# A change to a kernel

A Trainium2 kernel in raw Bass for eight cores. Each change is traced through the code before it is run; then its result is given, and at the end why.

## The inputs

From the reference program:

~~~python
kernel_name = 'mk_seq_postln_d1_jaxref_r8_e93d8a'
~~~

The reference program's inputs, by name, type and shape, before any split over the cores:

~~~text
L0_attn_x: float32 [2, 2048, 128]
L0_attn_W_in: float32 [128, 512]
L0_attn_conv_w: float32 [256, 1, 4]
L0_attn_conv_b: float32 [256]
L0_attn_W_x: float32 [256, 33]
L0_attn_A_log: float32 [256, 16]
L0_attn_D_param: float32 [256]
L0_attn_dt_bias: float32 [256]
L0_attn_W_out: float32 [256, 128]
L0_ffn_w_gate: float32 [352, 128]
L0_ffn_w_up: float32 [352, 128]
L0_ffn_w_down: float32 [128, 352]
~~~

## The kernel

This version passes the check below. Parts that the changes do not touch are left out, as marked.

~~~python
from contextlib import ExitStack
import concourse.bass as bass
from concourse import mybir
F32 = mybir.dt.float32
BF16 = mybir.dt.bfloat16
ALU = mybir.AluOpType
ACT = mybir.ActivationFunctionType
AX_X = mybir.AxisListType.X
P = 128
DM = 128
NH = 2
DI = NH * P
NS = 16
NTAP = 4
HALO = NTAP - 1
FI = 352
FJ = -(-FI // P)
FP = FJ * P
QB = 16
# ... lines 20 to 26 left out
T = 512
N_PRE_T = 3 * T
LEN = (T, 2 * T, T)
N_PRE = len(LEN) - 1
SEG = N_PRE
OFF = tuple(sum(LEN[:c]) for c in range(N_PRE + 1))
PIECES = tuple(n // T for n in LEN)
ALL_T = sum(LEN)
TT = T // P
GROUPS = tuple((t, t + 1) for t in range(TT))
Q_FIRST = tuple(lo * FI // QB for lo, _ in GROUPS)
VEC_STATES = ((0, 2, 5, 7, 9, 12, 14), (1, 3, 7, 10, 14))
# ... lines 39 to 58 left out
AT_TURN = 14
FFN_ORDER = (0, 1, 2, 0, 0, 3, 0, 1, 0, 1, 0, 1, 0, 2, 0, 2, 1, 2, 0, 1, 0, 1, 1, 2, 3, 2, 3, 2, 3, 2, 1, 3,
             1, 3, 3, 3, 2, 0, 2, 3, 0, 3, 0, 0, 0, 1, 1, 0, 1, 0, 2, 1, 2, 1, 3, 2, 3, 1, 2, 1, 2, 3, 3, 3,
             2, 2, 3, 3, 0, 1, 0, 1, 2, 2, 3, 3, 2, 3)
N_WEIGHT = 8
N_WIDE = N_WEIGHT // 2
N_BROW = 2
N_CROW = 3
# ... lines 67 to 73 stand in the diff
ROWS = N_SPLIT * 2 * NS
LOOK = 2
LAG = 2
WARM_UP = 12
WARM_FIR = 14
WARM_X = (16, 0, 0, 0)
WARM_H = (4, 2, 2, 0)
QSTEPS = 8
Q_ABS = 5
PACK = {}
for _name, _width in (("conv_b", NH), ("taps", NH * NTAP), ("dt_bias", NH), ("D", NH), ("valid", N_PRE_T // T), ("A_log", NH * NS),
                      ("W_x", NH * (2 * NS + 1)), ("eye", P), ("pick", 2 * NS)):
    PACK[_name] = (sum(w for _, w in PACK.values()), _width)
PACK_COLS = sum(w for _, w in PACK.values())
def is_vec(c, s):
    return s in VEC_STATES[c]
def drives(c, s, half=NH - 1):
    done = sum(t < s + (half == NH - 1) for t in VEC_STATES[c]) * PIECES[c]
    return sum(len(VEC_STATES[b]) * PIECES[b] for b in range(c)) + done + (half < NH - 1)
def weighed(c, s, half=NH - 1):
    done = sum(t not in VEC_STATES[c] for t in range(s + (half == NH - 1))) * PIECES[c]
    return sum((NS - len(VEC_STATES[b])) * PIECES[b] for b in range(c)) + done + (half < NH - 1)
# ... lines 96 to 102 stand in the diff
    return max(((b, t) for b in range(N_PRE) for t in VEC_STATES[b] if (b, t) < (c, s)), default=None)
def mamba_ffn_program(nc, x_pre, x_seg, x_rows, pack, taps, w_in_d, w_out_d, w_ffn, out):
    ctx = ExitStack()
    with ctx:
        def sb(name, shape, dt=F32):
            return ctx.enter_context(nc.sbuf_tensor(name, shape, dt))
        def bank(name):
            return ctx.enter_context(nc.psum_tensor(name, [P, T], F32))
        def sem(name):
            return ctx.enter_context(nc.semaphore(name))
        packed = sb("packed", [P, PACK_COLS])
        def param(name, *shape):
            at, width = PACK[name]
            t = packed[:, at:at + width]
            return t.rearrange("p (h n) -> p h n", h=NH) if shape else t
        conv_bias, dt_b, d_skip, valid, ident, pick = (param(n) for n in ("conv_b", "dt_bias", "D", "valid", "eye", "pick"))
# ... lines 119 to 130 left out
        minus_half = sb("minus_half", [P, TT])
        eps = sb("eps", [P, TT])
# ... lines 133 to 136 left out
        pick_row = sb("pick_row", [ROWS, 2 * NS], BF16)
        neg_eye = sb("neg_eye", [(N_SPLIT - 1) * 2 * NS, 2 * NS], BF16)
        bc_rest = sb("bc_rest", [4 * NS, T])
        bc_parts = sb("bc_parts", [ROWS, ALL_T], BF16)
        dt = sb("dt", [P, NH, ALL_T])
        u = sb("u", [P, NH, ALL_T])
        lag = sb("lag", [P, NH, 1 + N_PRE_T])
        weight = sb("weight", [P, N_WEIGHT, NH * T])
# ... lines 145 to 150 stand in the diff
        stats = sb("stats", [P, 2, TT, 6])
        mean_var = sb("mean_var", [P, 2, TT, 2])
        rstd = sb("rstd", [P, 2, TT])
        shift = sb("shift", [P, 2, TT])
        x1 = sb("x1", [P, TT, DM])
        x1_q = sb("x1_q", [P, TT, DM])
        x1_qt = sb("x1_qt", [P, T])
        gate = sb("gate", [P, TT, FI])
        hid = sb("hid", [P, TT, FI])
        w_raw = gate[:, :, :].rearrange("p t f -> p (t f)")[:, 0:WCOLS]
        w_quant = hid[:, :, :].rearrange("p t f -> p (t f)")[:, 0:3 * FP]
        hid_q = sb("hid_q", [P, TT, FP])
        hid_qt = sb("hid_qt", [P, FJ, T])
        out_rows = sb("out_rows", [P, TT, DM])
        q_scale = sb("q_scale", [P, TT * FI // QB])
        q_inv = sb("q_inv", [P, TT * FI // QB])
        q_n = sb("q_n", [P, TT * FI])
        q_m = sb("q_m", [P, WCOLS])
        x_scale = sb("x_scale", [P, TT, DM // QB])
        x_mid = sb("x_mid", [P, TT, DM])
        def tokens(c, piece=None):
            if piece is None:
                return slice(OFF[c], OFF[c] + LEN[c])
            return slice(OFF[c] + piece * T, OFF[c] + (piece + 1) * T)
# ... lines 175 to 178 left out
        def c_row_at(s):
            return xc[:, 0, s % N_CROW * T:(s % N_CROW + 1) * T]
        def weight_at(c, s, half):
            if PIECES[c] == 2:
                return weight[:, s % N_WIDE * 2 + half]
            return weight[:, s % N_WEIGHT, half * T:(half + 1) * T]
        kd_banks = ctx.enter_context(nc.psum_tensor("kd_banks", [P, 4, T], F32))
        row_banks = ctx.enter_context(nc.psum_tensor("row_banks", [P, 4, T], F32))
        def wide(banks, first):
            return banks[:, first:first + 2].rearrange("p b t -> p (b t)")
        d_banks = kd_banks[:, 2:4]
        d_bank = [kd_banks[:, 2 + half] for half in range(NH)]
        b_bank = [row_banks[:, i] for i in range(4)]
        k_bank = [kd_banks[:, i] for i in range(2)]
        conv_bank = [k_bank, [wide(kd_banks, 0), wide(kd_banks, 2)], k_bank]
        fir_bank = [wide(kd_banks, 2), wide(kd_banks, 0)]
        r_bank = [k_bank[0], wide(kd_banks, 0), k_bank[0]]
        bc_bank = [k_bank[1], wide(kd_banks, 2), k_bank[1]]
        zero_bank = [b_bank[3], wide(kd_banks, 0)]
        drive_banks = [row_banks[:, 2:4], kd_banks[:, 2:4]]
        drive_wide = wide(kd_banks, 2)
        def piece_of(bank, piece):
# ... lines 201 to 209 stand in the diff
            return banks[:, first * n * P:(first + 1) * n * P]
        out_at = [tile_at(banks[0], g) for g, banks in enumerate(first_banks)]
        x_m_at = [tile_at(banks[0], g, 2) for g, banks in enumerate(first_banks)]
        turn_x_at = [tile_at(banks[0], g, 3) for g, banks in enumerate(first_banks)]
        gate_at = [[bank[:, 0:FI] for bank in banks] for banks in first_banks]
        up_at = [[bank[:, 0:FI] for bank in banks] for banks in second_banks]
        down_at = [tile_at(banks[0], g) for g, banks in enumerate(second_banks)]
        turn_h_at = [banks[0][:, 0:FP] for banks in first_banks]
        h_m_at = [banks[0][:, 0:FI] for banks in second_banks]
# ... lines 219 to 251 left out
        bc_ready = sem("bc_ready")
        v_ready = sem("v_ready")
        sp_exp = sem("sp_exp")
        sp_ln = sem("sp_ln")
        dt_ready = sem("dt_ready")
        lag_ready = sem("lag_ready")
        u_ready = sem("u_ready")
        b_rep = sem("b_rep")
        drive_done = sem("drive_done")
        w_ready = sem("w_ready")
# ... lines 262 to 267 stand in the diff
        b_row_ready = sem("b_row_ready")
        pdrive_ready = sem("pdrive_ready")
        c_ready = sem("c_ready")
        h_ready = sem("h_ready")
        prod_ready = sem("prod_ready")
        v_prod_ready = sem("v_prod_ready")
        summed = sem("summed")
        y_ready = sem("y_ready")
        out_done = sem("out_done")
        bn = [[sem(f"bn{i}_{p}") for p in range(len(GROUPS))] for i in range(2)]
        mv = [[sem(f"mv{i}_{p}") for p in range(len(GROUPS))] for i in range(2)]
        var = [[sem(f"var{i}_{p}") for p in range(len(GROUPS))] for i in range(2)]
        shift_ready = [[sem(f"shift_ready{i}_{p}") for p in range(len(GROUPS))] for i in range(2)]
        rstd_ready = [[sem(f"rstd_ready{i}_{p}") for p in range(len(GROUPS))] for i in range(2)]
        normed = [[sem(f"normed{i}_{p}") for p in range(len(GROUPS))] for i in range(2)]
# ... lines 283 to 298 stand in the diff
        @block.sync
        def _(sp):
            first = T + HALO
            sp.dma_start(pre_t[:, 0:first], x_pre[:, 0:first]).then_inc(first_loaded, 16)
            for half in reversed(range(NH)):
                at = slice(half * P, (half + 1) * P)
                sp.dma_start(taps_bc[:, at, :], taps[:, at, :].broadcast_to([P, P, NTAP])).then_inc(taps_loaded[half], 16)
                if half == 1:
                    sp.dma_start(pre_t[:, first:], x_pre[:, first:]).then_inc(pre_loaded, 16)
# ... lines 308 to 312 left out
            for (lo, hi), last_norm in zip(GROUPS, normed[1]):
# ... lines 314 to 316 left out
            sp.wait_ge(stored, 16 * len(GROUPS))
        @block.tensor
        def _(pe):
            mm, turn = nc.tensor.matmul, nc.tensor.transpose
            def conv(c, half, piece, taps):
                if piece == 0 and taps[0] == 0:
                    if c == 1 and half == 0:
                        pe.wait_ge(dt_ready, NH)
                        pe.wait_ge(bc_ready, 1)
# ... lines 326 to 330 left out
                    if c == SEG:
                        pe.wait_ge(x_loaded, 32)
                        pe.wait_ge(lag_ready, N_PRE * NH)
                for tap in taps:
                    if c == SEG:
                        moving = seg_t[:, tap:tap + T]
                    else:
                        first = OFF[c] + piece * T + HALO - tap
                        moving = pre_t[:, first:first + T]
                    last = mm(piece_of(conv_bank[c][half], piece), w_conv[:, tap, half * P:(half + 1) * P], moving,
                              start=tap == 0, stop=tap == NTAP - 1)
                if taps[-1] + 1 == NTAP and piece + 1 == PIECES[c]:
                    last.then_inc(conv_done[half], 1)
            def project(half):
                bank = fir_bank[half]
                mm(bank[:, 0:T], w_in[:, half * P:(half + 1) * P], pre_t[:, 0:T], start=True, stop=True)
                mm(bank[:, T:T + HALO], w_in[:, half * P:(half + 1) * P], pre_t[:, T:T + HALO],
                   start=True, stop=True).then_inc(projected, 1)
            def z(half):
                pe.wait_ge(acc_done, sums(*last_vec(1, AT_Z + 1)))
                mm(d_bank[half], w_in[:, DI + half * P:DI + (half + 1) * P], seg_t[:, HALO:HALO + T],
                   start=True, stop=True).then_inc(z_done, 1)
            def r(c, piece):
# ... lines 354 to 356 left out
                for half in range(NH):
                    last = mm(piece_of(r_bank[c], piece), w_x[:, half, 2 * NS:2 * NS + 1].broadcast_to([P, P]),
                              xc[:, half, tokens(c, piece)], start=half == 0, stop=half == NH - 1)
                last.then_inc(r_done, 1)
            def bc(c, piece):
# ... lines 362 to 364 left out
                for half in range(NH):
                    by = w_x[:, half, 0:2 * NS] if c == SEG else w_valid[:, OFF[c] // T + piece, half]
                    last = mm(piece_of(bc_bank[c], piece)[0:2 * NS], by, xc[:, half, tokens(c, piece)],
                              start=half == 0, stop=half == NH - 1)
                last.then_inc(bc_done, 1)
            def less(c, part):
# ... lines 371 to 374 left out
                for piece in range(PIECES[c]):
                    last = mm(piece_of(bc_bank[c], piece)[0:2 * NS], neg_eye[taken, :], bc_parts[taken, tokens(c, piece)],
                              start=False, stop=True, skip_group_check=True)
                last.then_inc(rest_done, 1)
            def row_read(c, s):
                if is_vec(c, s):
                    pe.wait_ge(drive_done, drives(c, s))
                else:
                    pe.wait_ge(acc_done, sums(c, s))
            def stay_warm(bank, products):
                last = None
                for _ in range(products):
                    last = mm(bank, zeros[:, 0:P], zeros[:, 0:bank.shape[-1]], start=True, stop=True)
                return last
            def zero_r():
                pe.wait_ge(dt_ready, 2 * NH)
                for piece in range(PIECES[1]):
                    last = stay_warm(piece_of(zero_bank[1], piece), 1)
                last.then_inc(d_zeroed, 1)
            def row(c, s):
                if s == 0:
                    pe.wait_ge(bc_ready, c + 1)
                if (c, s) == (0, 0):
                    pe.wait_ge(pick_ready, 1)
                if s >= N_BROW:
                    row_read(c, s - N_BROW)
                if (c, s) == (1, 0):
                    pe.wait_ge(acc_done, sums(*last_vec(1, 0)))
                if (c, s) == (1, 1):
                    row_read(0, NS - 2)
                    row_read(0, NS - 1)
                for piece in range(PIECES[c]):
# ... lines 407 to 418 stand in the diff
                    last = turn(k_bank[n % 2][:, j * P:(j + 1) * P],
                                w_quant[:, (n * FJ + j) * P:(n * FJ + j + 1) * P], ident)
                last.then_inc(w_turned, 1)
            pe.wait_ge(zeros_ready, 1)
            stay_warm(zero_bank[0], WARM_UP).then_inc(d_zeroed, 1)
            pe.wait_ge(first_loaded, 16)
            pe.wait_ge(w_loaded, 16)
            for half in range(NH):
                project(half)
            stay_warm(b_bank[0], WARM_FIR)
# ... lines 429 to 431 left out
            for s in range(N_BROW):
                row(0, s)
            conv(1, 1, 1, range(NTAP))
            for s in range(NS):
                if s + N_BROW < NS:
                    row(0, s + N_BROW)
# ... lines 438 to 450 left out
            for s in range(NS):
                if s + N_BROW < NS:
                    row(1, s + N_BROW)
                if s == AT_SEG_TAPS: conv(SEG, 0, 0, range(0, 2))
                if s == AT_SEG_TAPS + 1: conv(SEG, 0, 0, range(2, 4))
                if s == AT_SEG_TAPS + 2: conv(SEG, 1, 0, range(0, 2))
                if s == AT_SEG_TAPS + 3: conv(SEG, 1, 0, range(2, 4))
                if s == AT_Z:
                    z(0)
                    z(1)
                if s == AT_R[1]: r(SEG, 0)
# ... lines 462 to 482 stand in the diff
                for half in range(NH):
                    mm(y_bank[half][:, :], skip_diag[:, half], xc[:, half, tokens(SEG)], start=True, stop=False)
            def add(s, half):
                if (s, half) in V_PROD:
                    pe.wait_ge(v_prod_ready, V_PROD.index((s, half)) + 1)
                else:
                    pe.wait_ge(prod_ready, NH * s + half + 1)
                mm(y_bank[half][:, :], ident, prod_at(s, half), start=False,
                   stop=s == NS - 1).then_inc(summed, 1)
            def out_proj(g):
                pe.wait_ge(y_ready, g + 1)
                pe.wait_ge(h_ready, NH * NS)
                pe.wait_ge(c_ready, NS)
                mm(out_at[g], ident, x_res[:, g], start=True, stop=False)
                for half in range(NH):
                    last = mm(out_at[g], y_gated[:, half, g * P:(g + 1) * P], w_out[:, half], start=False,
                              stop=half == NH - 1)
                last.then_inc(out_done, 1)
            def turn_qx(g):
                lo, hi = GROUPS[g]
# ... lines 503 to 520 stand in the diff
                       start=True, stop=True).then_inc(up_done, 1)
            def add_x1(g):
                pe.wait_ge(normed[0][g], 1)
                mm(down_at[g], ident, x1[:, g], start=True, stop=False)
            def turn_qh(g):
# ... lines 526 to 545 stand in the diff
            for s in range(NS - LAG, NS):
                for half in range(NH):
                    add(s, half)
            pe.wait_ge(res_loaded, 16)
            for g in range(len(GROUPS)):
                out_proj(g)
            pe.wait_ge(y_ready, len(GROUPS))
            stay_warm(second_banks[-1][-1][:, :], WARM_X[0])
# ... lines 554 to 565 left out
            for g in range(len(GROUPS)):
                pe.wait_ge(hid_ready[g], 1)
                stay_warm(turn_h_at[g], WARM_H[g])
# ... lines 569 to 579 left out
        def _(act):
            fn = nc.scalar.activation
# ... lines 582 to 586 left out
            def negative_a():
                fn(a_neg[:, :, :], a_log, ACT.Exp).then_inc(a_done, 1)
                act.wait_ge(a_done, 1)
                nc.scalar.mul(a_neg[:, :, :], a_neg[:, :, :], -1.0).then_inc(a_done, 1)
            def first_tap(half):
                act.wait_ge(loaded, 16)
                act.wait_ge(projected, half + 1)
                fn(xc[:, half, tokens(0)], fir_bank[half][:, HALO:HALO + T], ACT.Identity,
                   scale=fir_taps[:, half, 0:1]).then_inc(fir[half], 1)
            def silu_first(half):
                act.wait_ge(fir[half], NTAP)
                x = xc[:, half, tokens(0)]
                fn(x, x, ACT.Silu, bias=conv_bias[:, half:half + 1]).then_inc(xc_ready, 1)
            def silu_x(c, half):
                act.wait_ge(conv_done[half], c)
                fn(xc[:, half, tokens(c)], conv_bank[c][half], ACT.Silu, bias=conv_bias[:, half:half + 1]).then_inc(xc_ready, 1)
            def silu_of_z(half):
                act.wait_ge(z_done, half + 1)
                fn(silu_z[:, half], d_bank[half], ACT.Silu).then_inc(z_ready, 1)
            def take_bc(c, part):
                if part == 0:
                    act.wait_ge(bc_done, sum(PIECES[0:c + 1]))
                else:
# ... lines 610 to 615 stand in the diff
                fn(e, e, ACT.Exp).then_inc(sp_exp, 1)
            def log_of(c, half):
                act.wait_ge(sp_exp, c * NH + half + 1)
                e = dt[:, half, tokens(c)]
                fn(e, e, ACT.Ln, bias=1.0).then_inc(sp_ln, 1)
            def log_exp(c):
                exp_of(c, 0)
                exp_of(c, 1)
                log_of(c, 0)
                log_of(c, 1)
            def weights(c, s):
# ... lines 627 to 632 left out
                for half in range(NH):
                    if s == 0:
                        act.wait_ge(lag_ready, c * NH + half + 1)
                    fn(weight_at(c, s, half), lag[:, half, tokens(c)], ACT.Exp,
                       scale=a_neg[:, half, s:s + 1]).then_inc(w_ready, 1)
            def keep_weights(n):
                act.wait_ge(w_turned, n + 1)
                to = (gate_t[:, :], up_t[:, :], down_t[:, :, :].rearrange("p j d -> p (j d)"))[n]
                nc.scalar.copy(to, k_bank[n % 2][:, 0:FP]).then_inc(w_kept, 1)
# ... lines 642 to 646 left out
            nc.scalar.copy(pick_row[:, :], pick[0:ROWS, :]).then_inc(pick_ready, 1)
# ... lines 648 to 651 left out
            nc.scalar.copy(bc_parts[2 * NS:4 * NS, tokens(0)], bc_rest[2 * NS:4 * NS, 0:LEN[0]]).then_inc(bc_mid, 1)
            log_of(0, 1)
            act.wait_ge(wq, WQ_ABS - 1)
            fn(q_m[:, 0:WCOLS], q_n[:, 0:WCOLS], ACT.Abs, scale=MAGIC).then_inc(wq, 1)
            act.wait_ge(a_done, 2)
            for c in range(N_PRE):
                for s in range(NS):
                    weights(c, s)
                    n = c + 1
                    if s == AT_SILU[c]:
                        silu_x(n, 0)
                        silu_x(n, 1)
                        if n == SEG:
                            silu_of_z(0)
                            silu_of_z(1)
# ... lines 667 to 672 stand in the diff
            def seg_step(s):
                if s == 0:
                    act.wait_ge(dt_ready, (SEG + 1) * NH)
                if s < N_WEIGHT:
                    act.wait_ge(acc_done, sums(N_PRE - 1, NS - N_WIDE + s // 2))
                else:
                    act.wait_ge(h_ready, NH * (s - N_WEIGHT + 1))
# ... lines 680 to 699 stand in the diff
                if which == 0:
                    act.wait_ge(centred[g], 1)
                rows, to = ((out_at, x1), (down_at, out_rows))[which]
                fn(to[:, g], rows[g], ACT.Identity, bias=shift[:, which, g:g + 1],
                   scale=rstd[:, which, g:g + 1]).then_inc(normed[which][g], 1)
            def magnitude(q, n, to):
                act.wait_ge(q, Q_ABS - 1)
                fn(to, n, ACT.Abs, scale=MAGIC).then_inc(q, 1)
            def abs_x(g):
                at = slice(Q_FIRST[g] * QB, Q_FIRST[g] * QB + DM)
                magnitude(qx[g], q_n[:, at], x_m_at[g])
            def abs_h(g):
# ... lines 712 to 738 stand in the diff
            abs_x(0)
            norm_apply(1, 0)
            abs_x(1)
            keep_qx(0)
            norm_apply(2, 0)
            abs_x(2)
            silu_gate(0)
            norm_apply(3, 0)
# ... lines 747 to 763 left out
        def quantise(engine, ops, step, q, src, width, dst, first, magnitude, by):
            blocks = width // QB
            n_ = q_n[:, first * QB:(first + blocks) * QB]
            scale, inv = (t[:, first:first + blocks] for t in (q_scale, q_inv))
            def spread(t):
                return t.unsqueeze(2).broadcast_to([P, blocks, QB])
# ... lines 770 to 773 left out
            if step == 1:
                ops.tensor_reduce(scale, by_block(src), AX_X, ALU.max, apply_absolute_value=True).then_inc(q, 1)
            if step == 2:
                ops.tensor_scalar(scale, scale, 1.0 / 6.0, 1e-12, ALU.mult, ALU.max).then_inc(q, 1)
            if step == 3:
                ops.reciprocal(inv, scale).then_inc(q, 1)
# ... lines 780 to 788 left out
        def quantise_hid(engine, ops, g, step):
            if step == 1:
                engine.wait_ge(hid_ready[g], 1)
            first = Q_FIRST[g]
            quantise(engine, ops, step, qh[g], hid[:, g], FI,
                     hid_q[:, g, 0:FI].rearrange("p (b k) -> p b k", k=QB), first, h_m_at[g],
                     q_scale[:, first:first + FI // QB])
# ... lines 796 to 804 left out
        def by_weight_block(t):
            return t[:, 0:WCOLS // QB].unsqueeze(2).broadcast_to([P, WCOLS // QB, QB])
        @block.vector
        def _(vec):
            V = nc.vector
            def clamp(c):
                vec.wait_ge(r_done, sum(PIECES[0:c + 1]))
                for half in range(NH):
                    V.tensor_scalar(dt[:, half, tokens(c)], r_bank[c], dt_b[:, half:half + 1], LOGIT_MAX,
                                    ALU.add, ALU.min).then_inc(v_ready, 1)
            def softplus(c, half):
                vec.wait_ge(sp_ln, c * NH + half + 1)
                V.scalar_tensor_tensor(dt[:, half, tokens(c)], r_bank[c], dt_b[:, half:half + 1],
                                       dt[:, half, tokens(c)], ALU.add, ALU.max).then_inc(dt_ready, 1)
            def run_lag(c, half):
# ... lines 820 to 825 left out
                V.tensor_tensor_scan(lag[:, half, 1 + OFF[c]:1 + OFF[c] + LEN[c]], zero_bank[c],
                                     dt[:, half, tokens(c)], lag[:, half, OFF[c]:OFF[c] + 1],
                                     ALU.max, ALU.add).then_inc(lag_ready, 1)
            def drive_step(c, s, half):
                if half == 0:
                    vec.wait_ge(b_rep, c * NS + s + 1)
                    vec.wait_ge(u_ready, c + 1)
                    if (c, s) == (0, VEC_STATES[0][0]):
                        vec.wait_ge(lag_ready, NH)
                    elif (c, s) == (1, VEC_STATES[1][0]):
                        vec.wait_ge(bc_ready, 2)
# ... lines 837 to 840 left out
                if PIECES[c] == 1:
                    row = row_bank(c, s).unsqueeze(1).broadcast_to([P, NH, T])
                    V.tensor_tensor(drive_banks[c], u[:, :, tokens(c)], row, ALU.mult).then_inc(drive_done, 1)
                else:
                    if half == 1:
                        vec.wait_ge(acc_done, sums(c, s, 0))
                    V.tensor_tensor(drive_wide, u[:, half, tokens(c)], row_bank(c, s),
                                    ALU.mult).then_inc(drive_done, 1)
            def sum_half(c, s, half):
# ... lines 850 to 857 left out
                w = weight_at(c, s, half)
                V.scalar_tensor_tensor(w, w, 1.0, by, ALU.mult, ALU.mult,
                                       accum_out=acc[:, c, half, s:s + 1]).then_inc(acc_done, 1)
            def first_state():
                vec.wait_ge(acc_done, NH * NS * N_PRE)
                V.tensor_tensor(h0[:, :, :], acc[:, 0], acc[:, 1], ALU.add).then_inc(h0_step, 1)
            def seg_drive_step(s, half):
# ... lines 865 to 874 stand in the diff
                    vec.wait_ge(h0_step, 1)
                if s >= N_H:
                    vec.wait_ge(prod_ready, NH * (s - N_H) + half + 1)
                vec.wait_ge(w_ready, sums(SEG, s, half))
# ... lines 879 to 884 stand in the diff
                V.tensor_tensor_scan(h_at(s, half), w, drive,
                                     h0[:, half, s:s + 1], ALU.mult, ALU.add).then_inc(h_ready, 1)
            def weigh_h(s, half):
                vec.wait_ge(c_ready, s + 1)
                vec.wait_ge(h_ready, NH * s + half + 1)
                vec.wait_ge(summed, NH * (s - N_PROD + 1))
                V.tensor_tensor(prod_at(s, half), h_at(s, half), c_row_at(s), ALU.mult).then_inc(v_prod_ready, 1)
            def gate_y(g):
                vec.wait_ge(summed, NH * NS)
                vec.wait_ge(z_ready, NH)
                at = slice(GROUPS[g][0] * P, GROUPS[g][1] * P)
                V.tensor_tensor(y_gated[:, :, at], y_banks[:, :, at], silu_z[:, :, at], ALU.mult).then_inc(y_ready, 1)
            def norm_stats(g, which):
# ... lines 898 to 904 stand in the diff
                for t in range(*GROUPS[g]):
                    last = V.bn_aggr(mean_var[:, which, t], stats[:, which, t])
                last.then_inc(mv[which][g], 1)
            def centre(g):
                vec.wait_ge(mv[0][g], 1)
                V.tensor_scalar(x_mid[:, g], out_at[g], mean_var[:, 0, g, 0:1], None, ALU.subtract).then_inc(centred[g], 1)
            def norm_apply_last(g):
                vec.wait_ge(rstd_ready[1][g], 1)
                V.tensor_scalar(out_rows[:, g], down_at[g], mean_var[:, 1, g, 0:1], rstd[:, 1, g:g + 1],
                                ALU.subtract, ALU.mult).then_inc(normed[1][g], 1)
            def hidden(g, t):
                vec.wait_ge(up_done, t + 1)
                vec.wait_ge(gate_ready[t], 1)
                V.tensor_tensor(hid[:, t], gate[:, t], up_at[g][t - GROUPS[g][0]], ALU.mult).then_inc(hid_ready[t], 1)
            def ffn_step(g, step):
# ... lines 920 to 923 left out
                if 4 <= step < 8: quantise_x1(vec, V, g, step - 3)
                if 8 <= step < 10: quantise_x1(vec, V, g, step - 2)
                if step == 10: hidden(g, g)
                if 11 <= step < 15: quantise_hid(vec, V, g, step - 10)
                if 15 <= step < 17: quantise_hid(vec, V, g, step - 9)
# ... lines 929 to 931 left out
            V.memset(lag[:, :, 0:1], 0.0).then_inc(lag0_ready, 1)
            vec.wait_ge(loaded, 16)
            for half in range(NH):
                vec.wait_ge(projected, half + 1)
                x = xc[:, half, tokens(0)]
                for tap in range(NTAP):
                    moved = fir_bank[half][:, HALO - tap:HALO - tap + T]
                    by = fir_taps[:, half, tap:tap + 1]
                    if tap > 0:
                        vec.wait_ge(fir[half], tap)
                        V.scalar_tensor_tensor(x, moved, by, x, ALU.mult, ALU.add).then_inc(fir[half], 1)
                    elif half == 0:
                        V.tensor_scalar(x, moved, by, None, ALU.mult).then_inc(fir[half], 1)
# ... lines 945 to 947 left out
            V.tensor_reduce(w_scale, weight_blocks(w_raw), AX_X, ALU.max, apply_absolute_value=True).then_inc(wq, 1)
            vec.wait_ge(wq, 1)
            V.tensor_scalar(w_scale, w_scale, 1.0 / 6.0, 1e-12, ALU.mult, ALU.max).then_inc(wq, 1)
            vec.wait_ge(wq, 2)
            V.reciprocal(w_inv, w_scale).then_inc(wq, 1)
            vec.wait_ge(wq, 3)
            V.tensor_scalar(w_inv, w_inv, SHRINK, None, ALU.mult).then_inc(wq, 1)
            clamp(0)
            high, mid, low = (bc_parts[n * 2 * NS:(n + 1) * 2 * NS, tokens(0)] for n in range(N_SPLIT))
            rest = bc_rest[2 * NS:4 * NS, 0:LEN[0]]
            vec.wait_ge(bc_done, 1)
            V.tensor_copy(high, k_bank[1][0:2 * NS, 0:LEN[0]]).then_inc(bc_part, 1)
            vec.wait_ge(bc_part, 1)
            V.tensor_tensor(rest, k_bank[1][0:2 * NS, 0:LEN[0]], high, ALU.subtract).then_inc(bc_high, 1)
            softplus(0, 0)
            vec.wait_ge(bc_mid, 1)
            V.tensor_tensor(low, rest, mid, ALU.subtract).then_inc(bc_ready, 1)
# ... lines 965 to 980 left out
            for s in range(NS):
# ... lines 982 to 984 left out
                elif s + 1 < NS and is_vec(1, s + 1):
                    drive_step(1, s + 1, 0)
                sum_half(1, s, 1)
                if s == AT_CLAMP[1]: clamp(SEG)
                if s == AT_SOFTPLUS[1]:
                    softplus(SEG, 0)
                    softplus(SEG, 1)
            for half in range(NH):
                seg_drive_step(0, half)
            first_state()
# ... lines 995 to 1001 stand in the diff
                weigh_h(s, half)
            reached = [0] * len(GROUPS)
            for g in FFN_ORDER:
                ffn_step(g, reached[g])
                reached[g] += 1
        @block.gpsimd
        def _(pool):
            G = nc.gpsimd
# ... lines 1010 to 1014 left out
            def dt_times_x(c):
                pool.wait_ge(dt_ready, (c + 1) * NH)
                pool.wait_ge(xc_ready, (c + 1) * NH)
                to, step, x = (t[:, :, tokens(c)] for t in (u, dt, xc))
                G.tensor_tensor(to, step, x, ALU.mult).then_inc(u_ready, 1)
# ... lines 1020 to 1025 left out
            def round_weights(done):
                pool.wait_ge(wq, done)
# ... lines 1028 to 1032 left out
            def weigh_u(c, s):
                pool.wait_ge(u_ready, c + 1)
                if PIECES[c] == 1:
                    pool.wait_ge(w_ready, sums(c, s))
                    w = weight[:, s % N_WEIGHT].rearrange("p (h t) -> p h t", h=NH)
                    G.tensor_tensor(w, w, u[:, :, tokens(c)], ALU.mult).then_inc(z_weighted, 1)
                    return
                for half in range(NH):
                    pool.wait_ge(w_ready, sums(c, s, half))
                    w = weight_at(c, s, half)
                    G.tensor_tensor(w, w, u[:, half, tokens(c)], ALU.mult).then_inc(z_weighted, 1)
            def weigh_h(s, half):
                pool.wait_ge(c_ready, s + 1)
                pool.wait_ge(h_ready, NH * s + half + 1)
                if s >= N_PROD:
                    pool.wait_ge(summed, NH * (s - N_PROD) + half + 1)
                G.tensor_tensor(prod_at(s, half), h_at(s, half), c_row_at(s), ALU.mult).then_inc(prod_ready, 1)
            def drive_own(s):
                n = pool_drives(s)
                pool.wait_ge(u_ready, SEG + 1)
                pool.wait_ge(b_row_ready, n)
                if n > 2:
                    pool.wait_ge(h_ready, NH * (POOL_DRIVES[n - 3] + 1))
                row = b_row[:, (n - 1) % 2].unsqueeze(1).broadcast_to([P, NH, T])
                G.tensor_tensor(pool_drive[:, n % 2], u[:, :, tokens(SEG)], row, ALU.mult).then_inc(pdrive_ready, 1)
            def inverse_deviation(g, which):
                lo, hi = GROUPS[g]
# ... lines 1060 to 1070 left out
            for n in range(N_PRE_T // T):
                last = G.tensor_scalar(w_valid[:, n], w_x[:, :, 0:2 * NS], valid[:, n:n + 1], None, ALU.mult)
            last.then_inc(w_valid_ready, 1)
            for half in reversed(range(NH)):
                pool.wait_ge(w_loaded, 16)
                pool.wait_ge(taps_loaded[half], 16)
                at = slice(half * P, (half + 1) * P)
                for tap in range(NTAP):
                    last = G.tensor_tensor(w_conv[:, tap, at], w_in[:, at], taps_bc[:, at, tap], ALU.mult)
                last.then_inc(wc_ready, 1)
            for half in range(NH):
                last = G.tensor_scalar(skip_diag[:, half], ident, d_skip[:, half:half + 1], None, ALU.mult)
            last.then_inc(skip_ready, 1)
# ... lines 1084 to 1086 left out
            for c in range(N_PRE):
# ... lines 1088 to 1095 left out
            if 1 in POOL_DRIVES: drive_own(1)
            for s in range(NS):
                if s + DRIVE_EARLY in POOL_DRIVES:
# ... lines 1099 to 1119 left out
            for g in range(len(GROUPS)):
                quantise_hid(pool, G, g, QSTEPS)
            for g in range(len(GROUPS)):
# ... lines 1123 to 1173 left out
~~~

## The check

Each version is built for the chip and then run in the instruction-level simulator with its race detector on. The run must end, and the outputs must be finite and agree with the reference within bounds. A version can fail by a data race, a semaphore race, a deadlock, NaN or inf, wrong values, a read of memory that it has not written, or a refusal by the build. The simulator fills memory that was never written with NaN and refuses most reads of bytes that still belong to an earlier tile.

## Change 1, to the kernel above

~~~diff
--- before.py
+++ after.py
@@ -67,7 +67,11 @@
 N_PROD = 3
 N_H = 3
 V_PROD = ((NS - 1, 1),)
-POOL_DRIVES = (2, 5, 9, 14)
+POOL_DRIVES = (4, 8, 12)
+TURN_DRIVES = (3, 5, 7, 9, 11, 13, 15)
+TURN_EARLY = 2
+AT_TURN_B = 13
+AT_KEEP_B = 15
 DRIVE_EARLY = 2
 B_EARLY = 2
 N_SPLIT = 3
@@ -96,7 +100,11 @@
 def sums(c, s, half=NH - 1):
     return NH * (c * NS + s) + half + 1
 def seg_drives(s, half=NH - 1):
-    return NH * sum(t not in POOL_DRIVES for t in range(s)) + (half + 1) * (s not in POOL_DRIVES)
+    return NH * sum(in_place(t) for t in range(s)) + (half + 1) * in_place(s)
+def in_place(s):
+    return s not in POOL_DRIVES and s not in TURN_DRIVES
+def turn_drives(s):
+    return sum(t < s for t in TURN_DRIVES)
 def pool_drives(s):
     return sum(t <= s for t in POOL_DRIVES)
 def last_vec(c, s):
@@ -145,6 +153,9 @@
         acc = sb("acc", [P, N_PRE, NH, NS])
         h0 = sb("h0", [P, NH, NS])
         b_row = sb("b_row", [P, 2, T])
+        b_tokens = sb("b_tokens", [P, TT, NS])
+        u_tokens = sb("u_tokens", [P, TT, NH, P])
+        u_scaled = sb("u_scaled", [P, 2, TT, NH, P])
         pool_drive = sb("pool_drive", [P, 2, NH, T])
         y_gated = sb("y_gated", [P, NH, T])
         x_res = sb("x_res", [P, TT, DM])
@@ -201,9 +212,13 @@
             return bank[:, piece * T:(piece + 1) * T]
         def row_bank(c, s):
             return wide(row_banks, (s + 1) % N_BROW * 2) if PIECES[c] == 2 else b_bank[s % N_BROW]
-        seg_b_bank, seg_c_bank = b_bank[2:4], b_bank[0:2]
+        turned_bank, c_bank = b_bank[2:4], b_bank[0]
+        u_turn_bank = b_bank[2]
+        b_tokens_bank = k_bank[1][:, 0:TT * NS]
+        def seg_b_bank(s):
+            return b_bank[3 if s == 0 else 1]
         y_bank, y_banks = k_bank, kd_banks[:, 0:2]
-        tile_first, tile_second = (*d_bank, *seg_c_bank), (*seg_b_bank, *k_bank)
+        tile_first, tile_second = (*d_bank, *b_bank[0:2]), (*b_bank[2:4], *k_bank)
         first_banks, second_banks = ([banks[lo:hi] for lo, hi in GROUPS] for banks in (tile_first, tile_second))
         def tile_at(banks, g, first=0):
             n = GROUPS[g][1] - GROUPS[g][0]
@@ -262,6 +277,12 @@
         z_weighted = sem("z_weighted")
         acc_done = sem("acc_done")
         h0_step = sem("h0_step")
+        b_turned = sem("b_turned")
+        b_kept = sem("b_kept")
+        u_turned = sem("u_turned")
+        u_kept = sem("u_kept")
+        u_scaled_ready = sem("u_scaled_ready")
+        drive_turned = sem("drive_turned")
         sb_rep = sem("sb_rep")
         sc_rep = sem("sc_rep")
         sdrive_ready = sem("sdrive_ready")
@@ -283,16 +304,16 @@
         centred = [sem(f"centred{p}") for p in range(len(GROUPS))]
         x_scaled = [sem(f"x_scaled{p}") for p in range(len(GROUPS))]
         qx = [sem(f"qx{p}") for p in range(len(GROUPS))]
-        qx_turned = [sem(f"qx_turned{p}") for p in range(len(GROUPS))]
-        qxt = [sem(f"qxt{p}") for p in range(len(GROUPS))]
+        qx_turned = sem("qx_turned")
+        qxt = sem("qxt")
         gate_done = sem("gate_done")
         gate_ready = [sem(f"gate_ready{t}") for t in range(TT)]
         up_done = sem("up_done")
         hid_ready = [sem(f"hid_ready{t}") for t in range(TT)]
         qh = [sem(f"qh{p}") for p in range(len(GROUPS))]
-        qh_turned = [sem(f"qh_turned{p}") for p in range(len(GROUPS))]
-        qht = [sem(f"qht{p}") for p in range(len(GROUPS))]
-        down_done = [sem(f"down_done{p}") for p in range(len(GROUPS))]
+        qh_turned = sem("qh_turned")
+        qht = sem("qht")
+        down_done = sem("down_done")
         stored = sem("stored")
         n_ffn_loads = 2
         block = ctx.enter_context(nc.Block())
@@ -407,12 +428,19 @@
                     last = mm(piece_of(row_bank(c, s), piece), pick_row[:, s:s + 1].broadcast_to([ROWS, P]),
                               bc_parts[:, tokens(c, piece)], start=True, stop=True)
                 last.then_inc(b_rep, 1)
+            def turn_b():
+                pe.wait_ge(bc_ready, SEG + 1)
+                for tile in range(TT):
+                    last = mm(b_tokens_bank[:, tile * NS:(tile + 1) * NS],
+                              bc_parts[:, OFF[SEG] + tile * P:OFF[SEG] + (tile + 1) * P], pick_row[:, 0:NS],
+                              start=True, stop=True)
+                last.then_inc(b_turned, 1)
             def turn_weights(n):
                 pe.wait_ge(wq, WQ_STEPS)
                 if n == 0:
                     pe.wait_ge(dt_ready, (SEG + 1) * NH)
                 if n == 1:
-                    pe.wait_ge(bc_ready, SEG + 1)
+                    pe.wait_ge(b_kept, 1)
                 if n == 2:
                     pe.wait_ge(w_kept, 1)
                 for j in range(FJ):
@@ -462,21 +490,54 @@
                 if s == AT_BC[1]: bc(SEG, 0)
                 if s == AT_LESS[1]: less(SEG, 1)
                 if s == AT_LESS2[1]: less(SEG, 2)
+                if s == AT_TURN_B: turn_b()
                 if s == AT_TURN:
                     for part in range(3):
                         turn_weights(part)
-            def seg_rows(s):
-                for banks, first, at, done in ((seg_b_bank, 0, s, sb_rep), (seg_c_bank, 2, NS + s, sc_rep)):
+            def turn_u(half):
+                pe.wait_ge(u_ready, SEG + 1)
+                if half == 0:
+                    row_read(N_PRE - 1, NS - 2)
+                else:
+                    pe.wait_ge(u_kept, half)
+                for tile in range(TT):
+                    last = turn(u_turn_bank[:, tile * P:(tile + 1) * P],
+                                u[:, half, OFF[SEG] + tile * P:OFF[SEG] + (tile + 1) * P], ident)
+                last.then_inc(u_turned, 1)
+            def turn_drive(s):
+                n = turn_drives(s)
+                pe.wait_ge(u_scaled_ready, n + 1)
+                if n == 0:
+                    pe.wait_ge(u_kept, NH)
+                    pe.wait_ge(sdrive_ready, seg_drives(0))
+                for half in range(NH):
+                    if n > 0:
+                        pe.wait_ge(h_ready, NH * TURN_DRIVES[n - 1] + half + 1)
+                    for tile in range(TT):
+                        last = turn(turned_bank[half][:, tile * P:(tile + 1) * P], u_scaled[:, n % 2, tile, half], ident)
+                    last.then_inc(drive_turned, 1)
+            def b_row_read(s):
+                if s in POOL_DRIVES:
+                    pe.wait_ge(b_row_ready, pool_drives(s))
+                else:
+                    pe.wait_ge(sdrive_ready, seg_drives(s))
+            def seg_row(s):
+                if s in TURN_DRIVES:
+                    turn_drive(s)
+                else:
                     if s < 2:
-                        row_read(N_PRE - 1, NS - N_BROW + first // 2)
-                    elif first == 2:
-                        pe.wait_ge(c_ready, s - 1)
-                    elif s - 2 in POOL_DRIVES:
-                        pe.wait_ge(b_row_ready, pool_drives(s - 2))
+                        row_read(N_PRE - 1, NS - 2 + s)
                     else:
-                        pe.wait_ge(sdrive_ready, seg_drives(s - 2))
-                    mm(banks[s % 2], pick_row[:, at:at + 1].broadcast_to([ROWS, P]), bc_parts[:, tokens(SEG)],
-                       start=True, stop=True).then_inc(done, 1)
+                        b_row_read(max(t for t in range(s) if t not in TURN_DRIVES))
+                    mm(seg_b_bank(s), pick_row[:, s:s + 1].broadcast_to([ROWS, P]), bc_parts[:, tokens(SEG)],
+                       start=True, stop=True).then_inc(sb_rep, 1)
+            def c_row(s):
+                if s == 0:
+                    row_read(N_PRE - 1, NS - 1)
+                else:
+                    pe.wait_ge(c_ready, s)
+                mm(c_bank, pick_row[:, NS + s:NS + s + 1].broadcast_to([ROWS, P]), bc_parts[:, tokens(SEG)],
+                   start=True, stop=True).then_inc(sc_rep, 1)
             def skip():
                 pe.wait_ge(w_kept, 3)
                 pe.wait_ge(skip_ready, 1)
@@ -503,18 +564,17 @@
                 pe.wait_ge(qx[g], QSTEPS)
                 for t in range(lo, hi):
                     last = turn(turn_x_at[g][:, (t - lo) * P:(t - lo + 1) * P], x1_q[:, t], ident)
-                last.then_inc(qx_turned[g], 1)
+                last.then_inc(qx_turned, 1)
             def gate_proj(g):
                 lo, hi = GROUPS[g]
-                pe.wait_ge(qxt[g], 1)
+                pe.wait_ge(qxt, g + 1)
                 pe.wait_ge(normed[0][g], hi - lo)
                 for t in range(lo, hi):
                     mm(gate_at[g][t - lo], x1_qt[:, t * P:(t + 1) * P], gate_t[:, 0:FI],
                        start=True, stop=True).then_inc(gate_done, 1)
             def up_proj(g):
                 lo, hi = GROUPS[g]
-                pe.wait_ge(sdrive_ready, seg_drives(NS - 1))
-                pe.wait_ge(b_row_ready, len(POOL_DRIVES))
+                pe.wait_ge(h_ready, NH * NS)
                 pe.wait_ge(y_ready, len(GROUPS))
                 for t in range(lo, hi):
                     mm(up_at[g][t - lo], x1_qt[:, t * P:(t + 1) * P], up_t[:, 0:FI],
@@ -526,20 +586,25 @@
                 pe.wait_ge(qh[g], QSTEPS)
                 for j in range(FJ):
                     last = turn(turn_h_at[g][:, j * P:(j + 1) * P], hid_q[:, g, j * P:(j + 1) * P], ident)
-                last.then_inc(qh_turned[g], 1)
+                last.then_inc(qh_turned, 1)
             def down(g):
-                pe.wait_ge(qht[g], 1)
+                pe.wait_ge(qht, g + 1)
                 for j in range(FJ):
                     last = mm(down_at[g], hid_qt[:, j, g * P:(g + 1) * P], down_t[:, j], start=False, stop=j == FJ - 1)
-                last.then_inc(down_done[g], 1)
+                last.then_inc(down_done, 1)
             pe.wait_ge(bc_ready, SEG + 1)
-            for s in range(LOOK):
-                seg_rows(s)
+            seg_row(0)
+            c_row(0)
+            turn_u(0)
+            seg_row(1)
             skip()
+            turn_u(1)
             pe.wait_ge(ffn_loaded, 16 * n_ffn_loads)
             for s in range(NS):
                 if s + LOOK < NS:
-                    seg_rows(s + LOOK)
+                    seg_row(s + LOOK)
+                if s + 1 < NS:
+                    c_row(s + 1)
                 if s >= LAG:
                     for half in range(NH):
                         add(s - LAG, half)
@@ -610,6 +675,9 @@
                     act.wait_ge(rest_done, (c - 1) * (N_SPLIT - 1) + part)
                 nc.scalar.copy(bc_parts[part * 2 * NS:(part + 1) * 2 * NS, tokens(c)],
                                bc_bank[c][0:2 * NS]).then_inc(bc_part if part < N_SPLIT - 1 else bc_ready, 1)
+            def keep_b():
+                act.wait_ge(b_turned, 1)
+                nc.scalar.copy(b_tokens[:, :, :].rearrange("p t n -> p (t n)"), b_tokens_bank).then_inc(b_kept, 1)
             def exp_of(c, half):
                 act.wait_ge(v_ready, c * NH + half + 1)
                 e = dt[:, half, tokens(c)]
@@ -667,6 +735,7 @@
                         exp_tables()
                     if s == AT_DT[c]:
                         log_exp(n)
+                    if c == 1 and s == AT_KEEP_B: keep_b()
                     if s == AT_HIGH[c]: take_bc(n, 0)
                     if s == AT_MID[c]: take_bc(n, 1)
                     if s == AT_THIRD[c]: take_bc(n, 2)
@@ -680,20 +749,31 @@
                 for half in range(NH):
                     to = weight_at(SEG, s, half)
                     if s in POOL_DRIVES:
-                        act.wait_ge(h_ready, NH * (s - 1) + half + 1)
+                        act.wait_ge(h_ready, NH * max(t for t in range(s) if t not in TURN_DRIVES) + half + 1)
                         to = d_bank[half]
                     fn(to, dt[:, half, tokens(SEG)], ACT.Exp, scale=a_neg[:, half, s:s + 1]).then_inc(w_ready, 1)
             def take_b(s):
-                act.wait_ge(sb_rep, s + 1)
+                act.wait_ge(sb_rep, s + 1 - turn_drives(s))
                 n = pool_drives(s) - 1
                 if n >= 2:
                     act.wait_ge(pdrive_ready, n - 1)
-                nc.scalar.copy(b_row[:, n % 2], seg_b_bank[s % 2]).then_inc(b_row_ready, 1)
+                nc.scalar.copy(b_row[:, n % 2], seg_b_bank(s)).then_inc(b_row_ready, 1)
+            def keep_u(half):
+                act.wait_ge(u_turned, half + 1)
+                nc.scalar.copy(u_tokens[:, :, half], u_turn_bank.rearrange("p (t d) -> p t d", t=TT)).then_inc(u_kept, 1)
+            def scale_u(s):
+                n = turn_drives(s)
+                act.wait_ge(u_kept, NH)
+                if n >= 2:
+                    act.wait_ge(drive_turned, NH * (n - 1))
+                for tile in range(TT):
+                    last = fn(u_scaled[:, n % 2, tile], u_tokens[:, tile], ACT.Copy, scale=b_tokens[:, tile, s:s + 1])
+                last.then_inc(u_scaled_ready, 1)
             def take_c(s):
                 act.wait_ge(sc_rep, s + 1)
                 if s >= N_CROW:
                     act.wait_ge(prod_ready, NH * (s - N_CROW + 1))
-                nc.scalar.copy(c_row_at(s), seg_c_bank[s % 2][:, :]).then_inc(c_ready, 1)
+                nc.scalar.copy(c_row_at(s), c_bank).then_inc(c_ready, 1)
             def norm_apply(g, which):
                 act.wait_ge(rstd_ready[which][g], 1)
                 act.wait_ge(shift_ready[which][g], 1)
@@ -712,27 +792,29 @@
                 at = slice(Q_FIRST[g] * QB, Q_FIRST[g] * QB + FI)
                 magnitude(qh[g], q_n[:, at], h_m_at[g])
             def keep_qx(g):
-                act.wait_ge(qx_turned[g], 1)
-                nc.scalar.copy(x1_qt[:, g * P:(g + 1) * P], turn_x_at[g]).then_inc(qxt[g], 1)
+                act.wait_ge(qx_turned, g + 1)
+                nc.scalar.copy(x1_qt[:, g * P:(g + 1) * P], turn_x_at[g]).then_inc(qxt, 1)
             def silu_gate(g):
                 act.wait_ge(gate_done, g + 1)
                 fn(gate[:, g], gate_at[g][0], ACT.Silu).then_inc(gate_ready[g], 1)
             def keep_qh(g):
-                act.wait_ge(qh_turned[g], 1)
+                act.wait_ge(qh_turned, g + 1)
                 nc.scalar.copy(hid_qt[:, :, g * P:(g + 1) * P],
-                               turn_h_at[g].rearrange("p (j t) -> p j t", t=P)).then_inc(qht[g], 1)
+                               turn_h_at[g].rearrange("p (j t) -> p j t", t=P)).then_inc(qht, 1)
             seg_step(0)
             if 1 in POOL_DRIVES: take_b(1)
             seg_step(1)
             for part in range(3):
                 keep_weights(part)
+            take_c(0)
+            keep_u(0)
+            keep_u(1)
             for s in range(NS):
-                if s == 0:
-                    take_c(0)
                 if s >= 2:
                     take_c(s - 1)
                     seg_step(s)
                 if s + B_EARLY in POOL_DRIVES: take_b(s + B_EARLY)
+                if s + TURN_EARLY in TURN_DRIVES: scale_u(s + TURN_EARLY)
             nc.scalar.preload_act_table_set("silu_and_others")
             take_c(NS - 1)
             norm_apply(0, 0)
@@ -865,10 +947,10 @@
                 if s == 0 and half == 0:
                     vec.wait_ge(u_ready, SEG + 1)
                     vec.wait_ge(acc_done, sums(*last_vec(SEG, 0)))
-                vec.wait_ge(sb_rep, s + 1)
+                vec.wait_ge(sb_rep, s + 1 - turn_drives(s))
                 if s > 0:
                     vec.wait_ge(h_ready, NH * (s - 1) + half + 1)
-                V.tensor_tensor(d_bank[half], u[:, half, tokens(SEG)], seg_b_bank[s % 2],
+                V.tensor_tensor(d_bank[half], u[:, half, tokens(SEG)], seg_b_bank(s),
                                 ALU.mult).then_inc(sdrive_ready, 1)
             def scan_step(s, half):
                 if s == 0 and half == 0:
@@ -879,6 +961,9 @@
                 if s in POOL_DRIVES:
                     vec.wait_ge(pdrive_ready, pool_drives(s))
                     w, drive = d_bank[half], pool_drive[:, pool_drives(s) % 2, half]
+                elif s in TURN_DRIVES:
+                    vec.wait_ge(drive_turned, NH * turn_drives(s) + half + 1)
+                    w, drive = weight_at(SEG, s, half), turned_bank[half]
                 else:
                     vec.wait_ge(sdrive_ready, seg_drives(s, half))
                     w, drive = weight_at(SEG, s, half), d_bank[half]
@@ -898,7 +983,7 @@
                 if which == 0:
                     vec.wait_ge(out_done, g + 1)
                 else:
-                    vec.wait_ge(down_done[g], 1)
+                    vec.wait_ge(down_done, g + 1)
                 V.bn_stats(stats[:, which, g], (out_at, down_at)[which][g]).then_inc(bn[which][g], 1)
             def norm_aggregate(g, which):
                 vec.wait_ge(bn[which][g], 1)
@@ -995,7 +1080,7 @@
             for s in range(NS):
                 for half in range(NH):
                     scan_step(s, half)
-                if s + 1 < NS and s + 1 not in POOL_DRIVES:
+                if s + 1 < NS and in_place(s + 1):
                     for half in range(NH):
                         seg_drive_step(s + 1, half)
             for s, half in V_PROD:
~~~

### Trace

1. The diff in order.
   - Constants: `POOL_DRIVES` becomes (4, 8, 12); `TURN_DRIVES` is (3, 5, ..., 15). In-place states are 0, 1, 2, 6, 10, 14.
   - `seg_drives` is recounted; `in_place` and `turn_drives` are new.
   - New SBUF: `b_tokens`, `u_tokens`, `u_scaled`.
   - Banks: C rows use row bank 0. B rows use bank 3 for s = 0, otherwise bank 1. Turned drives use banks 2 and 3, turned u uses bank 2, and token-major B uses `k_bank[1]` columns 0:64.
   - Six semaphores are added, and five per-group lists become counters.
   - PE: `turn_b`, `turn_u`, `turn_drive`, `seg_row`, `c_row`; `up_proj` waits on `h_ready`.
   - Act: `keep_b`, `keep_u`, `scale_u`, `take_b`, `take_c`, and the d_bank wait.
   - Vector: `seg_drive_step`, the `scan_step` branch, and the `down_done` wait.

2. `turn_b` shapes. Stationary is `bc_parts[:, 128 tokens]` [96, 128] bf16, moving is `pick_row[:, 0:NS]` [96, 16] bf16, output is [128, 16] fp32. `row` selects state s with the same `pick_row` column, so column s sums the three parts of B. Four `start=True` groups share one bank on disjoint columns. The Trainium skill's PSUM page says `first_mm` clears bits and not data, and nothing accumulates later, so all four results stand.

3. Is `k_bank[1]` free for it? `turn_b` waits `bc_ready` 3, posted by the last Act read of `bc_bank[SEG]`. The r values are in `k_bank[0]`. Next writer is `turn_weights(1)`, which waits `b_kept` 1. `turn_weights(0)` and `(2)` use bank 0, and `skip` waits `w_kept` 3. The bank is handed over cleanly.

4. Can `keep_b` hang? PE at s=13 has already issued `row(1, 15)`, so Vector does not starve for rows. Act reaches `keep_b` at s=15 and needs `bc_ready` 3, which needs `AT_THIRD[1]` below 15 and `AT_LESS2[1]` at most 13. Those constants are left out, so no failure can be read from them.

5. Does Act read `b_tokens` too early in `scale_u`, with no direct `b_kept` wait? `keep_b` posts `b_kept`, PE waits for it in `turn_weights(1)`, and Act `keep_weights(1)` waits `w_turned` 2 before any `scale_u`. That chain orders the write ahead of the scale-operand read. `u_tokens` is covered by `act.wait_ge(u_kept, NH)`.

6. Seg start on PE. `seg_row(0)` waits for the drive of (1,14), whose rows were in banks 2 and 3, then writes bank 3. `c_row(0)` waits for the sum of (1,15), banks 0 and 1. `turn_u(0)` writes bank 2 after `row_read(1,14)`. `seg_row(1)` takes bank 1 after (1,15). `skip` waits `w_kept` 3; Act gives it before `take_c(0)`, `keep_u(0)`. `turn_u(1)` waits `u_kept` 1 and then Act `keep_u(1)` sees `u_turned` 2. No cycle.

7. First turned drive, s=3. PE iteration 1 waits `u_scaled_ready` 1 (Act s=1), `u_kept` 2 (bank 2 read out) and `sdrive_ready` 2 (bank 3 read by both halves of state 0). It posts `drive_turned` 1 and 2; the scan waits 2*0+half+1. For s=5, n=1: each half waits `h_ready` 2*3+half+1, the scan that read that very bank. Act `scale_u(7)` reuses slot 0 after `drive_turned` 2, the end of state 3. Last, s=15: n=6, waits `u_scaled_ready` 7 and scan 13; its scaling waits `drive_turned` 10, the end of state 11.

8. Values: `u_scaled[:, slot, tile, half]` is [token, channel] times B per token. The transpose lands [channel, token] at tile*P, the same product as u times the B row. Activation operands are [P, 2, 128] with a [P, 1] scale. The Trainium skill's ScalarE page allows per-partition scale operands and puts copy in every table set. A scan takes one PSUM input in each branch: turned bank with SBUF weight, d_bank with SBUF weight, or d_bank with SBUF `pool_drive`.

9. B row counts. Rows issued are 0, 1, 2, 4, 6, 8, 10, 12, 14. `take_b(4)` waits 5-1=4; `take_b(8)` waits 9-3=6; `take_b(12)` waits 13-5=8; drive 14 waits 15-6=9. All match. Bank 1 reuse: `seg_row(2)` waits `sdrive_ready` 4 (state 1), `seg_row(4)` waits 6 (state 2), `seg_row(6)` waits `b_row_ready` 1, `seg_row(8)` waits 8 (state 6), `seg_row(14)` waits `b_row_ready` 3. Each waits for the true previous reader.

10. d_bank as weight for s=4: Act waits the scan of state 2, the last d_bank reader; state 3 used turned banks. For 8 it waits for scan 6, for 12 scan 10. The next Vector write, drive 6, waits `h_ready` of scan 5, after scan 4. Pool slots: n = 1, 2, 3 use slots 1, 0, 1 and the third waits `h_ready` 10, past scan 4.

11. Does the single C bank lock the queues? `c_row(s+1)` waits `c_ready` s+1, given by `take_c(s)`, which for s >= 1 runs at Act iteration s+1. PE iteration 2: `seg_row(4)` precedes `c_row(3)`. Act iteration 2 blocks in `take_b(4)` on that row, then takes C 2 in iteration 3, releasing `c_row(3)`. PE iteration 3: `turn_drive(5)` needs scan 3 and Act's `scale_u(5)`; Act does `take_c(2)`, `seg_step(3)` first, both fed. Iteration 6: Act `take_b(8)` needs PE `seg_row(8)`, which needs drive 6 after scan 5, fed by `turn_drive(5)` and `seg_step(5)`. PE iteration 5 needs `c_ready` 6, taken at the head of Act iteration 6. Iteration 13: `turn_drive(15)` needs Act 13, and Act 14's C 13 was issued at PE 12. The loop advances throughout.

12. Tail. `out_proj` waits all scans and all C copies, covering banks 0, 1 and d_banks. `up_proj` writes banks 2 and 3 after `h_ready` 32. The merged counters have one incrementing engine each, and `down_done` >= g+1 means group g if PE goes upward in g. The printed order is ascending; some Act and PE calls are left out.

13. Space: growth is 256 + 4096 + 8192 = 12544 B per partition. Several tensors are left out (h, prod, xc, pre), with possible aliasing, so the total cannot be formed. Fifteen list semaphores go against six new ones.

14. Forecast: the riskiest new access is the PE write of turned drives into banks 2 and 3, closed by `pe.wait_ge(h_ready, NH * TURN_DRIVES[n - 1] + half + 1)` and, at first, by `u_kept` and `sdrive_ready`. What remains is unprinted: the space total and the `AT_` constants. A pass is expected.

Verdict before the run: it passes the check (chance of passing: 80 in 100).

### Result

The version passed the check.

## Why change 1 passed

A near version deadlocked:

~~~text
DeadlockException: Deadlock detected!
simulate(): machine quiescent with 26 timeline(s) still parked — deadlock:
  core 0 I-1331: parked on SemWait { wait: SyncWait { sync_type: semaphore, id: 155, ant_name: Some("sb_rep"), wait_mode: sem_ge_imm, wait_value: Some(1), wait_reg: None }, receive_overhead_ns: 7 }
  core 0 I-1786: parked on SemWait { wait: SyncWait { sync_type: semaphore, id: 160, ant_name: Some("c_ready"), wait_mode: sem_ge_imm, wait_value: Some(1), wait_reg: None }, receive_overhead_ns: 8 }
[cut]
~~~

From that version to this one:

~~~diff
--- before.py
+++ after.py
@@ -522,5 +522,5 @@
                 else:
                     pe.wait_ge(sdrive_ready, seg_drives(s))
-            def seg_rows(s):
+            def seg_row(s):
                 if s in TURN_DRIVES:
                     turn_drive(s)
@@ -532,4 +532,5 @@
                     mm(seg_b_bank(s), pick_row[:, s:s + 1].broadcast_to([ROWS, P]), bc_parts[:, tokens(SEG)],
                        start=True, stop=True).then_inc(sb_rep, 1)
+            def c_row(s):
                 if s == 0:
                     row_read(N_PRE - 1, NS - 1)
@@ -593,7 +594,8 @@
                 last.then_inc(down_done, 1)
             pe.wait_ge(bc_ready, SEG + 1)
-            seg_rows(0)
+            seg_row(0)
+            c_row(0)
             turn_u(0)
-            seg_rows(1)
+            seg_row(1)
             skip()
             turn_u(1)
@@ -601,5 +603,7 @@
             for s in range(NS):
                 if s + LOOK < NS:
-                    seg_rows(s + LOOK)
+                    seg_row(s + LOOK)
+                if s + 1 < NS:
+                    c_row(s + 1)
                 if s >= LAG:
                     for half in range(NH):
@@ -801,8 +805,8 @@
             if 1 in POOL_DRIVES: take_b(1)
             seg_step(1)
-            keep_u(0)
             for part in range(3):
                 keep_weights(part)
             take_c(0)
+            keep_u(0)
             keep_u(1)
             for s in range(NS):
~~~

The change was easiest to break in queue order between the tensor and scalar engines. The tensor engine issues `turn_weights(2)`, which holds `pe.wait_ge(w_kept, 1)`, before the segment's first row and before `turn_u(0)`. This version runs `keep_weights(part)` ahead of `keep_u(0)`, so `w_kept` arrives.

The near version put `keep_u(0)` first. Act then waited for `u_turned` 1 while the tensor engine waited for `w_kept` 1, and each increment lay behind the other's wait. No `seg_rows(0)` row was issued. That fits the parked `sb_rep` >= 1 (likely Vector's first drive) and `c_ready` >= 1 (likely Pool's `weigh_h`).

The split into `seg_row` and `c_row` closes a second cycle, not run on its own. With the fused `seg_rows`, C row 3 in tensor trip 1 waits `c_ready` 3. Act gives that in `take_c(2)` in trip 3, after `take_b(4)` in trip 2. `take_b(4)` needs `sb_rep` 4, from the row for state 4, issued in tensor trip 2. In the passing order `seg_row(4)` precedes `c_row(3)`.

The rule comes from the code: each engine's queue executes its waits in program order, and a count issued behind a wait cannot come until that wait is met.

On a chip. No chip run of this version is shown, and a pass in the simulator leaves that open.

The trace in hindsight. Steps 6 and 11 decided it: `w_kept` 3 is given before `keep_u(0)`, and `seg_row(4)` precedes `c_row(3)`. Step 6 named the order but did not say that `turn_weights(2)` already needs `w_kept` 1, earlier than `skip`. Steps 4, 12 and 13 rested on left-out lines: `AT_THIRD` and `AT_LESS2`, some tail calls, and the space total of which only the 12544 B growth could be formed. The pass settles these for the build and the simulator.

To carry over. When a copy-out is added to one engine's queue, or two row issues share one call after a bank is made single, list both queues in program order. Check that no wait sits ahead of the increment the other engine needs to reach its own.
